# Gated linear attention, then a routed top-six expert layer with norm

A Trainium2 kernel in raw Bass, and a series of changes to it. Each change is traced through the code, then its result is given.

The kernel runs eight tiles of 128 tokens through gated linear attention, a residual norm and top-6 routing, scatters the rows to expert slots in DRAM, and then runs 32 pairs of experts, a shared expert and a final norm. Each engine has its own program: `run_tiles` calls a `tile_step` that works on several tiles at once, from `i + 2` (projections) down to `i - 2` (routing). Buffers such as `xT`, `xTd`, `tA` and `QK` are single and are handed over by counting semaphores or by the issue order inside one engine. The sync queue loads inputs and weights, keeps a ring of expert weights and gathers the slots; the gpsimd engine clears buffers, forms decay coefficients and issues the indirect scatters. No scheduler orders the work: only the semaphore waits and each engine's program order do.

## The inputs

The reference program's inputs, by name, type and shape:

~~~text
L0_attn_x: float32 [2, 512, 256]
L0_attn_Wq: float32 [256, 256]
L0_attn_Wk: float32 [256, 256]
L0_attn_Wv: float32 [256, 256]
L0_attn_Wg1: float32 [256, 16]
L0_attn_Wg2: float32 [16, 256]
L0_attn_bg2: float32 [256]
L0_attn_Wgate: float32 [256, 256]
L0_attn_norm_w: float32 [16]
L0_attn_Wo: float32 [256, 256]
L0_ffn_gate_w: float32 [64, 256]
L0_ffn_gate_up_proj: float32 [64, 256, 192]
L0_ffn_down_proj: float32 [64, 96, 256]
L0_ffn_shared_gate_w: float32 [192, 256]
L0_ffn_shared_up_w: float32 [192, 256]
L0_ffn_shared_down_w: float32 [256, 192]
~~~

## The kernel

This version passes the check below. Parts that the changes do not touch are left out, as marked.

~~~python
from contextlib import ExitStack
import numpy as np
import concourse.bass as bass
import concourse.mybir as mybir
F32 = mybir.dt.float32
U32 = mybir.dt.uint32
I32 = mybir.dt.int32
ALU = mybir.AluOpType
ACT = mybir.ActivationFunctionType
AX = mybir.AxisListType
P = 128
B, L, HID = 2, 512, 256
T = B * L
NT = T // P
TPB = L // P
KC = HID // P
H, D = 16, 16
C = 64
LOWR = 16
GLN = 16.0
EPS = 1e-5
E, K, CAP = 64, 6, 64
I = 96
SI = 192
SM = SI // I
NP = E // 2
ROW = HID + 3 * K
WCOL, ICOL, DCOL = HID, HID + K, HID + 2 * K
NOWHERE = 8192
RING = 12
GXR = 6
HEAD, TAIL = 4, 6
RING_FIRST, RING_END = HEAD - 2, NP - TAIL + 1
FIRST = RING_FIRST + RING
EXTRA = NP - RING_END
C_ID, C_BLK, C_TRI, C_ONE, C_CAUS, C_SCAN, C_EI, C_D, C_ECOL, C_PAR, C_EPS, C_END = np.cumsum(
# ... lines 37 to 53 left out
def alive(m, n):
    return not isinstance(m, int) or 0 <= m < n
def weight_place(p):
    return p if p < FIRST else RING_FIRST + (p - RING_FIRST) % RING if p < RING_END else p - RING_END + FIRST
def first(m):
    return isinstance(m, int) and m == 0
def build(nc, consts, x, Wq, Wk, Wv, Wg1, Wg2, bg2, Wgate, norm_w, Wo, gate_w, gup, down, sg_w, su_w, sd_w, out):
    slots = nc.dram_tensor("slot_rows", [E * CAP, ROW], F32, kind="Internal").ap()
    parts = nc.dram_tensor("choice_rows", [T * K, HID], F32, kind="Internal").ap()
    x_rows = x.rearrange("b (t p) h -> (b t) p h", p=P)
    out_rows = out.rearrange("b (t p) h -> (b t) p h", p=P)
    with ExitStack() as ctx:
        def sb(name, shape, dt=F32):
            return ctx.enter_context(nc.sbuf_tensor(name, shape, dt))
        def ps(name, shape):
            return ctx.enter_context(nc.psum_tensor(name, shape, F32))
        def sem(name):
            return ctx.enter_context(nc.semaphore(name))
# ... lines 72 to 116 left out
        EQ = sb("EQ", [P, KC * P])
        EK = sb("EK", [P, KC * P])
# ... lines 119 to 185 left out
        SC = ps("SC", [P, 4, 4 * C])
        SCb = SC[:, :, :].rearrange("p (b u) n -> p b (u n)", b=2)
        OG = VO
        XTb, GUb, DNb = (tA, tB), (QK, VO), (PX, X7)
        HTb = (SC[:, 0, :], SC[:, 2, :])
        SHb = (QK, tB)
        SDb = CSb = (SC[:, 0, :], SC[:, 2, :])
        s = {}
        for n in ("cst w_low w_val w_gate w_qk raw nw xall fill zero pre prefilled wo_ready low1 "
                  "rawT rawE xTp xT lowp low Vp V zp qk absd expd lnd gk Dc ex ab kh qh kbd khTp Kt sc am fc Pp T0 T1 U "
                  "og sq sigm qbd ms msl rs sgt on of oTp oT Wop y mv vs vl rst x1 x1Tp x1T x1c x1Tc lgp lg mx ix nmx es idx oh "
                  "sel wr cum acc pm pos sf slot xrow rec "
                  "xtp xt gu sig hid hTp hT dn ev wd dsel dest "
                  "sgp sil shh sdp base hsum csp bnf mvf vfl rsf res").split():
            s[n] = sem("s_" + n)
# ... lines 201 to 203 left out
        d_gx = [sem(f"d_gx{k}") for k in range(GXR)]
        d_put = [sem(f"d_put{k}") for k in range(GXR)]
        d_cin = [sem(f"d_cin{m}") for m in range(NT)]
        d_out = sem("d_out")
        EARLY = range(0, 5)
        LATE = range(5, NT)
        NRAW = 5 * 16
        def half(m, par, per):
            return (m + (1 if par else 2)) * (per // 2)
        def run_tiles(eng, body):
            for i in range(-2, 2):
                body(i, i % 2)
            with eng.Fori(1, NT // 2 - 1) as h:
                body(h * 2, 0)
                body(h * 2 + 1, 1)
            for i in range(NT - 2, NT + 2):
                body(i, i % 2)
# ... lines 221 to 228 left out
        def run_shared(eng, body, tiles):
            for m in range(tiles.start, tiles.stop + 1):
                body(m, m < tiles.stop, m > tiles.start)
        def slot_loads(k, h):
            return h * (16 * RING // GXR) + (k // GXR + 1) * 16
        def put_done(k, h):
            return h * (16 * RING // GXR) + (k // GXR + 2) * 16
        def weight_loads(k, h):
            return h * 32 + ((k - RING_FIRST) // RING + 1) * 32 if RING_FIRST <= k < RING_END else 32
        block = ctx.enter_context(nc.Block())
        @block.sync
        def _(sp):
            def load_x(m, par):
                sp.dma_start(x_in[par][:, :], x_rows[m]).then_inc(d_xin[par], 16)
            sp.dma_start(cst[:, :], consts).then_inc(s["cst"], 16)
            load_x(0, 0)
            load_x(1, 1)
            def load_weight(t, w, n):
                sp.dma_start(t[:, :, :], w.rearrange("(c p) n -> p c n", p=P)).then_inc(s[n], 16)
            load_weight(wg1, Wg1, "w_low")
            load_weight(wv, Wv, "w_val")
            load_weight(wg, Wgate, "w_gate")
            sp.dma_start(wg2[0:LOWR, :], Wg2).then_inc(s["w_gate"], 16)
            sp.dma_start(wg2[LOWR:LOWR + 1, :], bg2.rearrange("(a n) -> a n", a=1)).then_inc(s["w_gate"], 16)
            load_weight(wq, Wq, "w_qk")
            load_weight(wk, Wk, "w_qk")
            sp.wait_ge(s["xTp"], 1)
            load_x(2, 0)
            sp.dma_start(x_all[:, :, :], x_rows.rearrange("t p h -> p t h")).then_inc(s["xall"], 16)
            for h in range(P // D):
                sp.dma_start(nw_col[h * D:(h + 1) * D, :], norm_w.rearrange("(d a) -> d a", a=1)).then_inc(s["nw"], 16)
            sp.wait_ge(s["xTp"], 2)
            load_x(3, 1)
            sp.wait_ge(s["fill"], 2)
            sp.dma_start(slots.rearrange("(p a) n -> p a n", p=P),
                          filler[:, 0:1, :].to_broadcast([P, E * CAP // P, ROW])).then_inc(s["prefilled"], 16)
            def load_weights(q):
                at = weight_place(q)
                sp.dma_start(wgu_r[:, at, :, :], gup[2 * q:2 * q + 2].rearrange("e (c p) n -> p (e c) n", p=P))\
                    .then_inc(d_w[at], 16)
                sp.dma_start(wdn_r[0:I, at, :, :], down[2 * q:2 * q + 2].rearrange("e p n -> p e n")).then_inc(d_w[at], 16)
            def load_slots(p):
                sp.dma_start(gx[:, p % GXR, :], slots[p * P:(p + 1) * P]).then_inc(d_gx[p % GXR], 16)
            for m in range(4, NT + 3):
                if m < NT:
                    sp.wait_ge(s["xTp"], m - 1)
                    load_x(m, m % 2)
                else:
                    sp.wait_ge(s["y"], m - 5)
                for q in range(2 * m - 8, 2 * m - 6):
                    load_weights(q)
            sp.wait_ge(s["og"], NT)
            for q in range(RING_END, NP):
                load_weights(q)
            for par in range(2):
                sp.wait_ge(d_scat[par], half(NT - 2 + par, par, K * 16))
            for p in range(GXR):
                load_slots(p)
            q = FIRST
            for p in range(GXR, NP):
                sp.wait_ge(s["xtp"], p - GXR + 1)
                sp.wait_ge(s["dsel"], p - GXR + 1)
                load_slots(p)
                if q < RING_END and (q - FIRST) * 5 <= (p - FIRST + GXR) * 3:
                    sp.wait_ge(s["dn"], q - RING + 1)
                    load_weights(q)
                    q += 1
            for k in range(GXR):
                sp.wait_ge(d_put[k], 16 * (1 + len(range(k, NP, GXR))))
            for m in range(NT):
                sp.dma_start(cin[m], parts[m * P * K:(m + 1) * P * K].rearrange("(p k) h -> p (k h)", k=K))\
                    .then_inc(d_cin[m], 16)
            for m in range(NT):
                sp.wait_ge(s["res"], m + 1)
                sp.dma_start(out_rows[m], res[m]).then_inc(d_out, 16)
            sp.wait_ge(d_out, 16 * NT)
        @block.gpsimd
        def _(pool):
            pool.memset(filler[:, :, :], 0.0).then_inc(s["fill"], 1)
            pool.wait_ge(s["fill"], 1)
            pool.memset(filler[:, :, ICOL:ICOL + K], -1.0).then_inc(s["fill"], 1)
            pool.memset(zeros[:, :], 0.0).then_inc(s["zero"], 1)
            for b in range(2):
                pool.memset(Vbd[b][:, :, :], 0.0).then_inc(s["pre"], 1)
                pool.memset(Vz[b][:, :, :], 0.0).then_inc(s["pre"], 1)
            pool.memset(Qbd[:, :, :, :], 0.0).then_inc(s["pre"], 1)
            pool.memset(Am[:, :, :, :], 0.0).then_inc(s["pre"], 1)
            pool.memset(fb[1][:, :], 1.0).then_inc(s["pre"], 1)
            pool.memset(sel_acc[:, :], 0.0).then_inc(s["pre"], 1)
            pool.memset(low[:, :], 1.0).then_inc(s["low1"], 1)
            for b in range(B):
                pool.memset(Sst[:, b * (TPB + 1), :], 0.0).then_inc(s["pre"], 1)
            pool.wait_ge(s["zero"], 1)
            pool.wait_ge(s["prefilled"], 16)
            for k in range(GXR):
                a, b = k * T // P // GXR, (k + 1) * T // P // GXR
                pool.dma_start(parts.rearrange("(p a) n -> p a n", p=P)[:, a * K:b * K, :].rearrange("p (a b) n -> p a (b n)", b=3),
                               zeros[:, :].unsqueeze(1).to_broadcast([P, (b - a) * K // 3, 3 * HID])).then_inc(d_put[k], 16)
            def coefficients(m, par):
                pool.wait_ge(s["ab"], m + 1)
                if alive(m - 2, NT):
                    pool.wait_ge(s["T1"], m - 1)
                pool.nop(nofuse=True)
                for c in range(2):
                    a = fa[par][:, :].rearrange("p (g c) -> p c g", c=2)[:, c, :]
                    b = (fb[par] if c else fb[1 - par])[:, :].rearrange("p (g c) -> p c g", c=2)[:, 1 - c, :]
                    pool.tensor_tensor(fc[par][:, c, :], a, b, ALU.mult).then_inc(s["fc"], 1)
            def dispatch(m, par):
                pool.wait_ge(s["xrow"], m + 1)
                pool.wait_ge(s["wr"], m + 1)
                pool.wait_ge(s["slot"], m + 1)
                pool.nop(nofuse=True)
                for k in range(K):
                    pool.indirect_dma_start(slots, bass.IndirectOffsetOnAxis(ap=slot_u[par][:, k:k + 1], axis=0),
                                            rows[par][:, :], None, bounds_check=last_slot,
                                            oob_is_err=False).then_inc(d_scat[par], 16)
            def tile_step(i, par):
                if alive(i + 1, NT):
                    coefficients(i + 1, 1 - par)
                if alive(i - 2, NT):
                    dispatch(i - 2, par)
            last_slot, last_part = pool.to_reg(E * CAP - 1), pool.to_reg(T * K - 1)
            run_tiles(pool, tile_step)
            for k in range(GXR):
                pool.wait_ge(d_put[k], 16)
            def put(p, k, h):
                if k >= 2:
                    q = (k - 2) % GXR
                    pool.wait_ge(s["dest"], p - 1)
                    pool.wait_ge(s["ev"], p - 1)
                    pool.nop(nofuse=True)
                    pool.indirect_dma_start(parts, bass.IndirectOffsetOnAxis(ap=dest[q][:, :], axis=0),
                                            eo[q][:, :], None, bounds_check=last_part, oob_is_err=False)\
                        .then_inc(d_put[q], 16)
            run_pairs(pool, put)
        @block.tensor
        def _(pe):
            def mm(o, a, b, start, stop=True):
                return pe.matmul(o, a, b, start=start, stop=stop, skip_group_check=True)
            def t_weights():
                pe.wait_ge(s["raw"], NRAW)
                for c in range(KC):
                    pe.transpose(SCb[:, 0, c * E:(c + 1) * E], raw_g[:, c * P:(c + 1) * P], ident[0:E, 0:E])
# ... lines 372 to 377 left out
                    for c in range(KC):
                        last = pe.transpose(X7[0:I, m * HID + c * P:m * HID + (c + 1) * P],
                                            raw_d[:, c, m * I:(m + 1) * I], ident)
                last.then_inc(s["rawT"], 1)
            def t_x(m, par):
                if first(m):
                    pe.wait_ge(s["cst"], 16)
                pe.wait_ge(d_xin[par], half(m, par, 16))
                if alive(m - 3, NT):
                    pe.wait_ge(s["y"], m - 2)
                for c in range(KC):
                    last = pe.transpose(tA[:, c * P:(c + 1) * P], x_in[par][:, c * P:(c + 1) * P], ident)
                last.then_inc(s["xTp"], 1)
            def t_k(m, par):
                pe.wait_ge(s["kh"], m + 1)
                pe.wait_ge(s["qh"], m + 1)
                for c in range(KC):
                    last = pe.transpose(QK[:, c * P:(c + 1) * P], Kh[:, c, :], ident)
                last.then_inc(s["khTp"], 1)
# ... lines 397 to 414 left out
            def low_rank(m, par):
                pe.wait_ge(s["xT"], m + 1)
                if first(m):
                    pe.wait_ge(s["w_low"], 16)
                if alive(m - 1, NT):
                    pe.wait_ge(s["kh"], m)
# ... lines 421 to 423 left out
                last.then_inc(s["lowp"], 1)
            def values(m, par):
                if first(m):
                    pe.wait_ge(s["w_val"], 16)
                if alive(m - 2, NT):
                    pe.wait_ge(s["on"], m - 1)
                for a in range(2):
                    for c in range(KC):
                        last = mm(VO[:, a * HID:(a + 1) * HID], xTd[:, 2 * c + a, :, :].rearrange("p h t -> p (h t)"),
                                  wv[:, c, :], c == 0, c == KC - 1)
                last.then_inc(s["Vp"], 1)
            def output_gate(m, par):
                if alive(m - 1, NT):
                    pe.wait_ge(s["sgt"], m)
                if first(m):
                    pe.wait_ge(s["w_gate"], 3 * 16)
                for c in range(KC):
                    mm(tB[:, HID:2 * HID], xT[:, c, :], wg[:, c, :], c == 0, c == KC - 1)
            def decay_in(m, par):
                pe.wait_ge(s["low"], m + 1)
                for g in range(KC):
                    last = mm(tB[:, g * P:(g + 1) * P], wg2[:, g * P:(g + 1) * P], low[:, :], False)
                last.then_inc(s["zp"], 1)
            def queries_keys(m, par):
                if first(m):
                    pe.wait_ge(s["w_qk"], 2 * 16)
                else:
                    pe.wait_ge(s["Kt"], m)
                for w, o in ((wq, 0), (wk, HID)):
                    for g in range(KC):
                        for c in range(KC):
                            last = mm(QK[:, o + g * P:o + (g + 1) * P], w[:, c, g * P:(g + 1) * P],
                                      xT[:, c, :], c == 0, c == KC - 1)
                last.then_inc(s["qk"], 1)
            def out_proj(m, par):
                pe.wait_ge(s["oT"], m + 1)
                if first(m):
                    pe.wait_ge(s["wo_ready"], 2)
                for c in range(KC):
                    last = mm(tA[:, 0:HID], oT[:, c, :], wo[:, c, :], c == 0, c == KC - 1)
                last.then_inc(s["Wop"], 1)
# ... lines 465 to 475 left out
            def t_x1(m, par):
                pe.wait_ge(s["x1"], m + 1)
                for c in range(KC):
                    last = pe.transpose(X7[:, c * P:(c + 1) * P], x1s[par][:, c * P:(c + 1) * P], ident)
                last.then_inc(s["x1Tp"], 1)
# ... lines 481 to 505 left out
            def logits(m, par):
                pe.wait_ge(s["x1T"], m + 1)
                if alive(m - 1, NT):
                    pe.wait_ge(s["lg"], m)
                for c in range(KC):
                    last = mm(X7[:, HID:HID + E], x1T[:, c, :], gwT[:, c, :], c == 0, c == KC - 1)
                last.then_inc(s["lgp"], 1)
# ... lines 513 to 537 left out
            def tile_step(i, par):
                now, nxt, prev = alive(i, NT), alive(i + 1, NT), alive(i - 1, NT)
                start, end = isinstance(i, int) and i == -1, isinstance(i, int) and i >= NT - 1
                if now:
                    state(i, par)
                if start:
                    t_weights()
                if nxt and not start:
                    values(i + 1, 1 - par)
                if prev:
                    out_proj(i - 1, 1 - par)
                if nxt:
                    queries_keys(i + 1, 1 - par)
                if start:
                    values(i + 1, 1 - par)
                if alive(i + 2, NT):
                    t_x(i + 2, par)
                if now:
                    attend(i, par)
                    attend_state(i, par)
                if alive(i - 2, NT):
                    count(i - 2, par)
                if prev:
                    t_x1(i - 1, 1 - par)
                if alive(i + 2, NT):
                    low_rank(i + 2, par)
                    output_gate(i + 2, par)
                if nxt:
                    scores(i + 1, 1 - par)
                if alive(i + 2, NT):
                    decay_in(i + 2, par)
                if nxt:
                    t_k(i + 1, 1 - par)
                if prev and end:
                    logits(i - 1, 1 - par)
                if now:
                    t_o(i, par)
                if prev and not end:
                    logits(i - 1, 1 - par)
                if end and i == NT:
                    shared_step(0, True, False)
# ... lines 579 to 581 left out
            def pair_step(p, k, h):
                if alive(p, NP):
                    pe.wait_ge(d_gx[k % GXR], slot_loads(k, h))
                    if alive(p - 2, NP):
                        pe.wait_ge(s["xt"], p - 1)
# ... lines 587 to 591 left out
                if alive(p - 2, NP):
                    if k == 2:
                        pe.wait_ge(s["base"], EARLY.stop)
                    pe.wait_ge(s["hid"], p - 1)
                    pe.transpose(HTb[k % 2][0:I, 0:P], hid[:, k % 2, :], ident).then_inc(s["hTp"], 1)
                if alive(p - 1, NP):
                    q, r = (k - 1) % 2, weight_place(k - 1)
# ... lines 599 to 618 left out
            for m in range(NT):
# ... lines 620 to 624 left out
                for k in range(K // 2):
                    mm(CSb[m % 2], ident, half_sum[m % 2][:, k * HID:(k + 1) * HID], k == 0, False)
                mm(CSb[m % 2], ident, base[:, m, :], False).then_inc(s["csp"], 1)
        @block.scalar
        def _(act):
            act.preload_act_table_set("natural_log_exp_and_others")
            def copy(o, i):
                return act.activation(o, i, ACT.Copy)
            def gate_in(m, par):
                act.wait_ge(s["og"], m + 1)
                act.activation(sq[:, :], OG[:, 0:HID], ACT.Square).then_inc(s["sq"], 1)
# ... lines 636 to 640 left out
            def ev_x(m, par):
                act.wait_ge(s["xTp"], m + 1)
                copy(xT[:, :, :].rearrange("p c t -> p (c t)"), tA[:, 0:256])
                copy(xTd[:, :, :, :], tA[:, 0:256].rearrange("p (u t) -> p u t", t=C).unsqueeze(2)
                     .to_broadcast([P, KC * 2, 2, C])).then_inc(s["xT"], 1)
            def ev_k(m, par):
                act.wait_ge(s["khTp"], m + 1)
                copy(Kt[:, :], QK[:, 0:HID]).then_inc(s["Kt"], 1)
            def ev_o(m, par):
                act.wait_ge(s["oTp"], m + 1)
                copy(oT[:, :, :].rearrange("p c t -> p (c t)"), tA[:, 256:512]).then_inc(s["oT"], 1)
            def ev_low(m, par):
                act.wait_ge(s["lowp"], m + 1)
                copy(low[0:LOWR, :], QK[0:LOWR, HID:HID + P]).then_inc(s["low"], 1)
            def ev_v(m, par):
                act.wait_ge(s["Vp"], m + 1)
                v = VO[:, :].rearrange("p (u n) -> p u n", n=2 * D)
                for h in range(2):
                    copy(Vbd[par][h * C:(h + 1) * C, :, h * D:(h + 1) * D], v[h * C:(h + 1) * C, :, h * D:(h + 1) * D])
                for c in range(2):
                    last = copy(Vz[par][c * C:(c + 1) * C, c, :], VO[c * C:(c + 1) * C, c * HID:(c + 1) * HID])
                last.then_inc(s["V"], 1)
            def soft(m, par):
                act.wait_ge(s["zp"], m + 1)
                act.activation(z_abs[:, :], tB[:, :], ACT.Abs).then_inc(s["absd"], 1)
                act.wait_ge(s["absd"], m + 1)
                act.activation(z_exp[:, :], z_abs[:, :], ACT.Exp, scale=-1.0).then_inc(s["expd"], 1)
                act.wait_ge(s["expd"], m + 1)
                if alive(m - 1, NT):
                    act.wait_ge(s["gk"], m)
                act.activation(z_ln[:, :], z_exp[:, :], ACT.Ln, bias=ones[:, 0:1]).then_inc(s["lnd"], 1)
            def ln_std(m, par):
                act.wait_ge(s["mv"], m + 1)
                act.activation(dev2[:, :], y[:, :], ACT.Square, bias=nmean[:, :], accum_out=vsum[:, :]).then_inc(s["vs"], 1)
                act.wait_ge(s["vs"], m + 1)
                act.activation(v_ln[:, :], vsum[:, :], ACT.Ln, bias=eps_col, scale=1.0 / HID).then_inc(s["vl"], 1)
                act.wait_ge(s["vl"], m + 1)
                act.activation(rstd[:, :], v_ln[:, :], ACT.Exp, scale=-0.5).then_inc(s["rst"], 1)
            def decays(m, par):
                act.wait_ge(s["gk"], m + 1)
                act.activation(sigm[:, :], lsg[:, HID:2 * HID], ACT.Exp).then_inc(s["sigm"], 1)
                act.wait_ge(s["Dc"], m + 1)
                d = Dc[:, :, :].rearrange("p u s -> p (u s)")
                act.activation(EQ[:, :], d, ACT.Exp, scale=1.0 / GLN)
                act.activation(EK[:, :], d, ACT.Exp, scale=-1.0 / GLN).then_inc(s["ex"], 1)
                if alive(m - 1, NT):
                    act.wait_ge(s["fc"], 2 * m)
                act.activation(fa[par][:, :], gk[:, :, 0], ACT.Exp, scale=1.0 / GLN)
                act.activation(fb[par][:, :], Dc[:, :, C - 1], ACT.Exp, scale=1.0 / GLN).then_inc(s["ab"], 1)
            def ev_x1(m, par):
                act.wait_ge(s["x1Tp"], m + 1)
                if alive(m - 1, NT):
                    act.wait_ge(s["x1Tc"], m)
                copy(x1T[:, :, :].rearrange("p c t -> p (c t)"), X7[:, 0:256]).then_inc(s["x1T"], 1)
            def keep_x1(m, par):
                act.wait_ge(s["x1"], m + 1)
                act.nop(nofuse=True)
                copy(x1_all[:, bass.ds(m, 1), :].rearrange("p a h -> p (a h)"), x1s[par][:, :]).then_inc(s["x1c"], 1)
# ... lines 699 to 703 left out
            def fill_rows(m, par):
                act.wait_ge(s["x1c"], m + 1)
                if alive(m - 2, NT):
                    act.wait_ge(d_scat[par], half(m - 2, par, K * 16))
                act.nop(nofuse=True)
                copy(rows[par][:, 0:HID], x1_all[:, bass.ds(m, 1), :].rearrange("p a h -> p (a h)")).then_inc(s["xrow"], 1)
            def ev_logits(m, par):
                act.wait_ge(s["lgp"], m + 1)
                copy(lg[:, :], X7[:, HID:HID + E]).then_inc(s["lg"], 1)
            def spread_q(m, par):
                act.wait_ge(s["qh"], m + 1)
                for j in range(4):
                    r = slice(32 * j, 32 * j + 32)
                    last = copy(Qbd[r, :, j, :], Qh[par][r, :, :].rearrange("p g (c t) -> p (g c) t", c=2))
                last.then_inc(s["qbd"], 1)
            def softmax(m, par):
                act.wait_ge(s["nmx"], m + 1)
                act.activation(e64[:, :], lg[:, :], ACT.Exp, bias=nmx[:, :], accum_out=esum[:, :])
                act.activation(e8[:, :], mx8[:, :], ACT.Exp, bias=nmx[:, :]).then_inc(s["es"], 1)
            act.dma_start(wo[:, :, :], Wo.rearrange("(c p) n -> p c n", p=P)).then_inc(s["raw"], 16)
            act.dma_start(raw_g[:, :], gate_w).then_inc(s["raw"], 16)
            for t, w in zip(raw_s, (sg_w, su_w)):
                act.dma_start(t[:, :, :], w.rearrange("(m p) n -> p m n", p=I)).then_inc(s["raw"], 16)
            act.dma_start(raw_d[:, :, :], sd_w.rearrange("(c p) n -> p c n", p=P)).then_inc(s["raw"], 16)
            act.wait_ge(s["cst"], 16)
            act.wait_ge(s["low1"], 1)
            act.wait_ge(s["pre"], 10)
            def tile_step(i, par):
                now, nxt, prev = alive(i, NT), alive(i + 1, NT), alive(i - 1, NT)
                if prev:
                    ev_o(i - 1, 1 - par)
                if alive(i - 2, NT):
                    ev_logits(i - 2, par)
                start = isinstance(i, int) and i == -1
                if nxt:
                    soft(i + 1, 1 - par)
                    if not start:
                        ev_v(i + 1, 1 - par)
                    decays(i + 1, 1 - par)
                last, end = isinstance(i, int) and i == NT - 1, isinstance(i, int) and i >= NT
                if end:
                    softmax(i - 2, par)
                if prev:
                    ln_std(i - 1, 1 - par)
                if alive(i + 2, NT):
                    ev_x(i + 2, par)
                if last:
                    gate_in(i, par)
                if alive(i - 2, NT) and not end:
                    softmax(i - 2, par)
                if last:
                    ev_x1(i - 1, 1 - par)
                if nxt:
                    spread_q(i + 1, 1 - par)
                if now and not last:
                    gate_in(i, par)
                if alive(i + 2, NT):
                    ev_low(i + 2, par)
                if now:
                    rms(i, par)
                if alive(i - 2, NT):
                    fill_rows(i - 2, par)
                if prev:
                    keep_x1(i - 1, 1 - par)
                    if not last:
                        ev_x1(i - 1, 1 - par)
                if nxt:
                    ev_k(i + 1, 1 - par)
                if start:
                    ev_v(i + 1, 1 - par)
                if prev:
                    keep_x1T(i - 1, 1 - par)
# ... lines 776 to 785 left out
            def pair_step(p, k, h):
# ... lines 787 to 797 left out
                if alive(p - 2, NP):
                    q, r = k % 2, (k - 2) % GXR
                    act.wait_ge(s["dn"], p - 1)
                    act.wait_ge(s["wd"], p - 1)
                    act.wait_ge(d_put[r], put_done(k - 2 - GXR, h))
                    act.activation(eo[r][:, :], DNb[q][:, 0:HID], ACT.Copy, scale=wsel[:, r:r + 1]).then_inc(s["ev"], 1)
            run_pairs(act, pair_step)
# ... lines 805 to 814 left out
        def _(dve):
            dve.wait_ge(s["cst"], 16)
            dve.wait_ge(s["pre"], 10)
            def keep_weights():
                dve.wait_ge(s["rawT"], 1)
                dve.tensor_copy(gwT[:, :, :].rearrange("p c e -> p (c e)"), SCb[:, 0, 0:KC * E]).then_inc(s["rawE"], 1)
                for n, bank in enumerate((SCb[:, 1, :], PX)):
                    dve.tensor_copy(sT[n][:, :, :].rearrange("p c i -> p (c i)"), bank[:, 0:KC * SI]).then_inc(s["rawE"], 1)
                dve.tensor_copy(sdT[:, :, :].rearrange("p m h -> p (m h)"), X7[0:I, :]).then_inc(s["rawE"], 1)
            def scale_wo():
                dve.wait_ge(s["raw"], NRAW)
                dve.wait_ge(s["nw"], 16 * (P // D))
                for c in range(KC):
                    dve.tensor_scalar(wo[:, c, :], wo[:, c, :], nw_col[:, 0:1], None, ALU.mult).then_inc(s["wo_ready"], 1)
            def squares(m, par):
                dve.wait_ge(s["sq"], m + 1)
                dve.tensor_reduce(ms[:, :], sq[:, :].rearrange("p (h d) -> p h d", d=D), AX.X, ALU.add).then_inc(s["ms"], 1)
            def gated(m, par):
                dve.wait_ge(s["rs"], m + 1)
                dve.tensor_tensor(on[:, :].rearrange("p (h d) -> p h d", d=D),
                                  OG[:, 0:HID].rearrange("p (h d) -> p h d", d=D),
                                  rs[:, :].unsqueeze(2).to_broadcast([P, H, D]), ALU.mult).then_inc(s["on"], 1)
                dve.wait_ge(s["on"], m + 1)
                dve.tensor_tensor(of[:, :], on[:, :], sgate[par][:, :], ALU.mult).then_inc(s["of"], 1)
            def causal(m, par):
                dve.wait_ge(s["sc"], m + 1)
                dve.nop(nofuse=True)
                dve.copy_predicated(Am[:, :, :, :], caus.unsqueeze(1).unsqueeze(1).to_broadcast([P, 4, 4, C]),
                                    SC[:, :, :].rearrange("p u (j t) -> p u j t", t=C)).then_inc(s["am"], 1)
            def post_sum(m, par):
                if first(m):
                    dve.wait_ge(s["xall"], 16)
                dve.wait_ge(s["Wop"], m + 1)
                dve.scalar_tensor_tensor(y[:, :], tA[:, 0:HID], 1.0, x_all[:, bass.ds(m, 1), :].rearrange("p a h -> p (a h)"),
                                         ALU.mult, ALU.add, accum_out=ysum[:, :]).then_inc(s["y"], 1)
            def post_mean(m, par):
                dve.wait_ge(s["y"], m + 1)
                dve.tensor_scalar(nmean[:, :], ysum[:, :], -1.0 / HID, None, ALU.mult).then_inc(s["mv"], 1)
            def post_norm(m, par):
                dve.wait_ge(s["rst"], m + 1)
                if alive(m - 2, NT):
                    dve.wait_ge(s["x1c"], m - 1)
                dve.tensor_scalar(x1s[par][:, :], y[:, :], nmean[:, :], rstd[:, :], ALU.add, ALU.mult)\
                    .then_inc(s["x1"], 1)
            def queried_state(m, par, c):
                slot = m + m // TPB
                src = Umid[:, :, :] if c else Sst[:, bass.ds(slot, 1), :].rearrange("p a (g n) -> p (a g) n", g=KC)
                if c:
                    dve.wait_ge(s["U"], 2 * m + 1)
                else:
                    dve.wait_ge(s["fc"], 2 * m + 2)
                    if alive(m - 1, NT):
                        dve.wait_ge(s["U"], 2 * m)
                        dve.wait_ge(s["og"], m)
                for g in range(KC):
                    last = dve.scalar_tensor_tensor(Tst[c][:, g, :], src[:, g, :], fc[par][:, c, g:g + 1], blk,
                                                    ALU.mult, ALU.mult)
                last.then_inc(s[f"T{c}"], 1)
            def closing_state(m, par, c):
                slot = m + m // TPB + 1
                dst = Sst[:, bass.ds(slot, 1), :].rearrange("p a (g n) -> p (a g) n", g=KC) if c else Umid[:, :, :]
                dve.wait_ge(s[f"T{c}"], m + 1)
                dve.wait_ge(s["Pp"], m + 1)
                dve.tensor_tensor(dst, PX[:, :].rearrange("p (g c n) -> p g c n", g=KC, c=2)[:, :, c, :],
                                  Tst[c][:, :, :], ALU.add).then_inc(s["U"], 1)
            def log_sigmoid(m, par):
                dve.wait_ge(s["lnd"], m + 1)
                dve.scalar_tensor_tensor(lsg[:, :], tB[:, :], 0.0, z_ln[:, :], ALU.min, ALU.subtract).then_inc(s["gk"], 1)
            def decay(m, par):
                dve.wait_ge(s["gk"], m + 1)
                dve.tensor_tensor_scan(Dc[:, :, :].rearrange("p u s -> p (u s)"), lsg[:, 0:HID], scan_keep, 0.0,
                                       ALU.add, ALU.mult).then_inc(s["Dc"], 1)
            def silu_gate(m, par):
                dve.wait_ge(s["sigm"], m + 1)
                dve.tensor_tensor(sgate[par][:, :], tB[:, HID:2 * HID], sigm[:, :], ALU.mult).then_inc(s["sgt"], 1)
            def decayed(m, par):
                dve.wait_ge(s["qk"], m + 1)
                dve.wait_ge(s["ex"], m + 1)
                dve.tensor_tensor(Kh[:, :, :].rearrange("p g t -> p (g t)"), QK[:, HID:2 * HID], EK[:, :], ALU.mult)\
                    .then_inc(s["kh"], 1)
                dve.scalar_tensor_tensor(Qh[par][:, :, :].rearrange("p g t -> p (g t)"), QK[:, 0:HID], D ** -0.5,
                                         EQ[:, :], ALU.mult, ALU.mult).then_inc(s["qh"], 1)
                dve.wait_ge(s["kh"], m + 1)
                for h in range(2):
                    last = dve.tensor_scalar(Kbd[:, :, h, :], Kh[:, :, :].rearrange("p g (c t) -> p (g c) t", c=2),
                                             cst[:, C_PAR + h:C_PAR + h + 1], None, ALU.mult)
                last.then_inc(s["kbd"], 1)
            def top8(m, par):
                dve.wait_ge(s["lg"], m + 1)
                dve.nop(nofuse=True)
                dve.max(mx8[:, :], lg[:, :]).then_inc(s["mx"], 1)
            def top8_index(m, par):
                dve.wait_ge(s["mx"], m + 1)
                dve.tensor_scalar(nmx[:, :], mx8[:, 0:1], -1.0, None, ALU.mult).then_inc(s["nmx"], 1)
                dve.max_index(ix8[:, :], mx8[:, :], lg[:, :]).then_inc(s["ix"], 1)
            def index_as_float(m, par):
                dve.wait_ge(s["ix"], m + 1)
                dve.tensor_copy(idx_f[:, :], ix8[:, 0:K]).then_inc(s["idx"], 1)
            def one_hot(m, par):
                dve.wait_ge(s["idx"], m + 1)
                dve.tensor_tensor(oh[:, :, :], eiota.unsqueeze(1).to_broadcast([P, K, E]),
                                  idx_f[:, :].unsqueeze(2).to_broadcast([P, K, E]), ALU.is_equal).then_inc(s["oh"], 1)
            def selection(m, par):
                dve.wait_ge(s["oh"], m + 1)
                dve.tensor_reduce(sel[:, :], oh[:, :, :].rearrange("p k e -> p e k"), AX.X, ALU.add).then_inc(s["sel"], 1)
            def place(m, par):
                dve.wait_ge(s["es"], m + 1)
                dve.reciprocal(erec[:, :], esum[:, :]).then_inc(s["rec"], 1)
                dve.wait_ge(s["cum"], m + 1)
                dve.tensor_tensor(pm[:, :, :], PX[:, 0:E].unsqueeze(1).to_broadcast([P, K, E]), oh[:, :, :],
                                  ALU.mult).then_inc(s["pm"], 1)
                dve.tensor_tensor(sel_acc[:, :], sel_acc[:, :], sel[:, :], ALU.add).then_inc(s["acc"], 1)
                dve.wait_ge(s["rec"], m + 1)
                if alive(m - 2, NT):
                    dve.wait_ge(d_scat[par], half(m - 2, par, K * 16))
                dve.tensor_scalar(rows[par][:, WCOL:WCOL + K], e8[:, 0:K], erec[:, :], None, ALU.mult)
                dve.tensor_copy(rows[par][:, ICOL:ICOL + K], idx_f[:, :])
                dve.tensor_copy(rows[par][:, DCOL:DCOL + K], cst[:, bass.ds(C_D + m * K, K)]).then_inc(s["wr"], 1)
                dve.wait_ge(s["pm"], m + 1)
                dve.tensor_reduce(pos[:, :], pm[:, :, :], AX.X, ALU.add).then_inc(s["pos"], 1)
            def place_end(m, par):
                dve.wait_ge(s["pos"], m + 1)
                dve.tensor_scalar(over[:, :], pos[:, :], CAP - 0.5, float(NOWHERE), ALU.is_ge, ALU.mult)
                dve.scalar_tensor_tensor(slot_f[:, :], idx_f[:, :], float(CAP), pos[:, :], ALU.mult, ALU.add).then_inc(s["sf"], 1)
                dve.wait_ge(s["sf"], m + 1)
                dve.tensor_tensor(slot_u[par][:, :], slot_f[:, :], over[:, :], ALU.add).then_inc(s["slot"], 1)
            def tile_step(i, par):
                now, nxt, prev = alive(i, NT), alive(i + 1, NT), alive(i - 1, NT)
                late = alive(i - 2, NT)
                start, last, after = (isinstance(i, int) and i == n for n in (-1, NT - 1, NT))
                if now:
                    queried_state(i, par, 0)
                if late:
                    top8(i - 2, par)
                if now:
                    closing_state(i, par, 0)
                if late:
                    top8_index(i - 2, par)
                if now:
                    queried_state(i, par, 1)
                if late:
                    index_as_float(i - 2, par)
                if now:
                    closing_state(i, par, 1)
                if last:
                    post_sum(i - 1, 1 - par)
                if nxt:
                    log_sigmoid(i + 1, 1 - par)
                if late:
                    one_hot(i - 2, par)
                if last:
                    post_mean(i - 1, 1 - par)
                if nxt:
                    decay(i + 1, 1 - par)
                if late:
                    selection(i - 2, par)
                if prev and not last:
                    post_sum(i - 1, 1 - par)
                    post_mean(i - 1, 1 - par)
                if start:
                    keep_weights()
                if nxt:
                    silu_gate(i + 1, 1 - par)
                    decayed(i + 1, 1 - par)
                if last:
                    squares(i, par)
                if prev and not after:
                    post_norm(i - 1, 1 - par)
                if late:
                    place(i - 2, par)
                if now and not last:
                    squares(i, par)
                if late:
                    place_end(i - 2, par)
                if after:
                    post_norm(i - 1, 1 - par)
                if now:
                    gated(i, par)
                if nxt:
                    causal(i + 1, 1 - par)
                if start:
                    scale_wo()
# ... lines 997 to 1010 left out
            def pair_step(p, k, h):
                if alive(p, NP):
                    r = k % GXR
                    dve.wait_ge(d_gx[r], slot_loads(k, h))
                    dve.wait_ge(d_put[r], put_done(k - GXR, h))
                    ecol = cst[:, bass.ds(C_ECOL + p, 1)]
                    dve.scalar_tensor_tensor(junk[:, :], gx[:, r, ICOL:ICOL + K], ecol, gx[:, r, WCOL:WCOL + K],
# ... lines 1018 to 1045 left out
            def norm(m):
                dve.wait_ge(s["rsf"], m + 1)
                dve.tensor_scalar(res[m], CSb[m % 2], mvf[:, 0:1], rstdf[:, :], ALU.subtract, ALU.mult)\
                    .then_inc(s["res"], 1)
# ... lines 1050 to 1056 left out
_INS = ["L0_attn_x", "L0_attn_Wq", "L0_attn_Wk", "L0_attn_Wv", "L0_attn_Wg1", "L0_attn_Wg2", "L0_attn_bg2",
        "L0_attn_Wgate", "L0_attn_norm_w", "L0_attn_Wo", "L0_ffn_gate_w", "L0_ffn_gate_up_proj", "L0_ffn_down_proj",
        "L0_ffn_shared_gate_w", "L0_ffn_shared_up_w", "L0_ffn_shared_down_w"]
def kernel(**inputs):
# ... lines 1061 to 1064 left out
    args = [nc.dram_tensor("consts", arrays["consts"].shape, F32, kind="ExternalInput").ap()]
    for name in _INS:
        a = np.ascontiguousarray(inputs[name])
        arrays[f"in_{name}"] = a
        args.append(nc.dram_tensor(f"in_{name}", a.shape, mybir.dt.from_np(a.dtype), kind="ExternalInput").ap())
    args.append(nc.dram_tensor("result", (B, L, HID), F32, kind="ExternalOutput").ap())
# ... lines 1071 to 1074 left out
~~~

## The check

Each version is built for the chip and then run in the instruction-level simulator with its race detector on. The run must end, and the outputs must be finite and agree with the reference within bounds. A version can fail by a data race (a PSUM bank conflict among them), a semaphore race, a deadlock, NaN or inf, wrong values, a read of memory that it has not written, or a refusal by the build. The simulator fills memory that was never written with NaN and refuses most reads of bytes that still belong to an earlier tile.

## Change 1, to the kernel above

~~~diff
--- before.py
+++ after.py
@@ -548,8 +548,6 @@
                     out_proj(i - 1, 1 - par)
                 if nxt:
                     queries_keys(i + 1, 1 - par)
-                if start:
-                    values(i + 1, 1 - par)
                 if alive(i + 2, NT):
                     t_x(i + 2, par)
                 if now:
@@ -568,6 +566,8 @@
                     decay_in(i + 2, par)
                 if nxt:
                     t_k(i + 1, 1 - par)
+                if start:
+                    values(i + 1, 1 - par)
                 if prev and end:
                     logits(i - 1, 1 - par)
                 if now:
@@ -740,22 +740,18 @@
                     if not start:
                         ev_v(i + 1, 1 - par)
                     decays(i + 1, 1 - par)
-                last, end = isinstance(i, int) and i == NT - 1, isinstance(i, int) and i >= NT
+                end = isinstance(i, int) and i >= NT
                 if end:
                     softmax(i - 2, par)
                 if prev:
                     ln_std(i - 1, 1 - par)
                 if alive(i + 2, NT):
                     ev_x(i + 2, par)
-                if last:
-                    gate_in(i, par)
                 if alive(i - 2, NT) and not end:
                     softmax(i - 2, par)
-                if last:
-                    ev_x1(i - 1, 1 - par)
                 if nxt:
                     spread_q(i + 1, 1 - par)
-                if now and not last:
+                if now:
                     gate_in(i, par)
                 if alive(i + 2, NT):
                     ev_low(i + 2, par)
@@ -765,8 +761,7 @@
                     fill_rows(i - 2, par)
                 if prev:
                     keep_x1(i - 1, 1 - par)
-                    if not last:
-                        ev_x1(i - 1, 1 - par)
+                    ev_x1(i - 1, 1 - par)
                 if nxt:
                     ev_k(i + 1, 1 - par)
                 if start:
@@ -941,52 +936,48 @@
             def tile_step(i, par):
                 now, nxt, prev = alive(i, NT), alive(i + 1, NT), alive(i - 1, NT)
                 late = alive(i - 2, NT)
-                start, last, after = (isinstance(i, int) and i == n for n in (-1, NT - 1, NT))
+                start, end = isinstance(i, int) and i == -1, isinstance(i, int) and i == NT
+                if late:
+                    top8(i - 2, par)
                 if now:
                     queried_state(i, par, 0)
                 if late:
-                    top8(i - 2, par)
+                    top8_index(i - 2, par)
                 if now:
                     closing_state(i, par, 0)
                 if late:
-                    top8_index(i - 2, par)
+                    index_as_float(i - 2, par)
                 if now:
                     queried_state(i, par, 1)
                 if late:
-                    index_as_float(i - 2, par)
+                    one_hot(i - 2, par)
                 if now:
                     closing_state(i, par, 1)
-                if last:
+                if late:
+                    selection(i - 2, par)
+                if nxt:
+                    log_sigmoid(i + 1, 1 - par)
+                if prev:
                     post_sum(i - 1, 1 - par)
                 if nxt:
-                    log_sigmoid(i + 1, 1 - par)
-                if late:
-                    one_hot(i - 2, par)
-                if last:
-                    post_mean(i - 1, 1 - par)
-                if nxt:
                     decay(i + 1, 1 - par)
-                if late:
-                    selection(i - 2, par)
-                if prev and not last:
-                    post_sum(i - 1, 1 - par)
+                if prev:
                     post_mean(i - 1, 1 - par)
                 if start:
                     keep_weights()
                 if nxt:
                     silu_gate(i + 1, 1 - par)
+                if prev and not end:
+                    post_norm(i - 1, 1 - par)
+                if nxt:
                     decayed(i + 1, 1 - par)
-                if last:
-                    squares(i, par)
-                if prev and not after:
-                    post_norm(i - 1, 1 - par)
                 if late:
                     place(i - 2, par)
-                if now and not last:
+                if now:
                     squares(i, par)
                 if late:
                     place_end(i - 2, par)
-                if after:
+                if prev and end:
                     post_norm(i - 1, 1 - par)
                 if now:
                     gated(i, par)
~~~

The change moves the first tile's `values` on the tensor engine to after `t_k`, drops the last-tile special order on the scalar engine, and reorders `tile_step` on the vector engine. Two things are to be checked: whether `logits`, `ev_x1` and `squares` of the last tiles wait on each other without a cycle, and whether `xTd` still holds tile 0 when `values(0)` reads it.

At step 7 the tensor engine runs `t_x1(6)`, then `logits(6)`, then `t_o(7)`, because `end` holds there. `logits(6)` needs `x1T` at 7 from `ev_x1(6)`, which needs `x1Tp` from `t_x1(6)`, which needs `x1` at 7 from `post_norm(6)`. On the vector engine `post_norm(6)` and `place(5)` now stand ahead of `squares(7)`. They use `rst` from `ln_std(6)` and `es` from `softmax(5)`, both ahead of `gate_in(7)` on the scalar engine. No link returns to `t_o(7)`, so these waits form no circle.

`xTd` is one buffer. `ev_x(m)` overwrites it once `xTp` reaches `m + 1` and waits for no reader; for tile 0, only the place of `values(0)` before the next `t_x` protects it. At step -1 the order is now `queries_keys(0)`, `t_x(1)`, `low_rank(1)`, and, after `t_k(0)`, `values(0)`.

`t_x(1)` raises `xTp` to 2, `ev_x(1)` writes tile 1 into `xTd`, and `low_rank(1)` waits for `xT` at 2. `values(0)` follows that wait, so its read is ordered, but the data are tile 1's. Tile 0 gets the values of tile 1, and its outputs are wrong.

Verdict: it gives wrong values.

Result: the version gave wrong values.

~~~text
output 0 (2, 512, 256): relative error 4.555e-01 (under 2e-2 is asked for); farthest at (0, 41, 176): 0.7304137945175171 for -4.510353088378906
~~~

## Change 2, to the kernel above

~~~diff
--- before.py
+++ after.py
@@ -191,7 +191,7 @@
         SHb = (QK, tB)
         SDb = CSb = (SC[:, 0, :], SC[:, 2, :])
         s = {}
-        for n in ("cst w_low w_val w_gate w_qk raw nw xall fill zero pre prefilled wo_ready low1 "
+        for n in ("ident cst w_low w_val w_gate w_qk raw nw xall fill zero pre prefilled wo_ready low1 "
                   "rawT rawE xTp xT lowp low Vp V zp qk absd expd lnd gk Dc ex ab kh qh kbd khTp Kt sc am fc Pp T0 T1 U "
                   "og sq sigm qbd ms msl rs sgt on of oTp oT Wop y mv vs vl rst x1 x1Tp x1T x1c x1Tc lgp lg mx ix nmx es idx oh "
                   "sel wr cum acc pm pos sf slot xrow rec "
@@ -240,18 +240,19 @@
         def _(sp):
             def load_x(m, par):
                 sp.dma_start(x_in[par][:, :], x_rows[m]).then_inc(d_xin[par], 16)
-            sp.dma_start(cst[:, :], consts).then_inc(s["cst"], 16)
-            load_x(0, 0)
-            load_x(1, 1)
             def load_weight(t, w, n):
                 sp.dma_start(t[:, :, :], w.rearrange("(c p) n -> p c n", p=P)).then_inc(s[n], 16)
+            sp.dma_start(ident, consts[:, C_ID:C_ID + P]).then_inc(s["ident"], 16)
+            load_x(0, 0)
             load_weight(wg1, Wg1, "w_low")
-            load_weight(wv, Wv, "w_val")
             load_weight(wg, Wgate, "w_gate")
             sp.dma_start(wg2[0:LOWR, :], Wg2).then_inc(s["w_gate"], 16)
             sp.dma_start(wg2[LOWR:LOWR + 1, :], bg2.rearrange("(a n) -> a n", a=1)).then_inc(s["w_gate"], 16)
+            sp.dma_start(cst[:, C_ID + P:C_END], consts[:, C_ID + P:C_END]).then_inc(s["cst"], 16)
             load_weight(wq, Wq, "w_qk")
             load_weight(wk, Wk, "w_qk")
+            load_weight(wv, Wv, "w_val")
+            load_x(1, 1)
             sp.wait_ge(s["xTp"], 1)
             load_x(2, 0)
             sp.dma_start(x_all[:, :, :], x_rows.rearrange("t p h -> p t h")).then_inc(s["xall"], 16)
@@ -289,7 +290,7 @@
                 sp.wait_ge(s["xtp"], p - GXR + 1)
                 sp.wait_ge(s["dsel"], p - GXR + 1)
                 load_slots(p)
-                if q < RING_END and (q - FIRST) * 5 <= (p - FIRST + GXR) * 3:
+                if q < RING_END and p >= FIRST - 3 + (q - FIRST) * 3 // 2:
                     sp.wait_ge(s["dn"], q - RING + 1)
                     load_weights(q)
                     q += 1
@@ -304,6 +305,7 @@
             sp.wait_ge(d_out, 16 * NT)
         @block.gpsimd
         def _(pool):
+            pool.memset(low[:, :], 1.0).then_inc(s["low1"], 1)
             pool.memset(filler[:, :, :], 0.0).then_inc(s["fill"], 1)
             pool.wait_ge(s["fill"], 1)
             pool.memset(filler[:, :, ICOL:ICOL + K], -1.0).then_inc(s["fill"], 1)
@@ -315,15 +317,15 @@
             pool.memset(Am[:, :, :, :], 0.0).then_inc(s["pre"], 1)
             pool.memset(fb[1][:, :], 1.0).then_inc(s["pre"], 1)
             pool.memset(sel_acc[:, :], 0.0).then_inc(s["pre"], 1)
-            pool.memset(low[:, :], 1.0).then_inc(s["low1"], 1)
             for b in range(B):
                 pool.memset(Sst[:, b * (TPB + 1), :], 0.0).then_inc(s["pre"], 1)
-            pool.wait_ge(s["zero"], 1)
-            pool.wait_ge(s["prefilled"], 16)
-            for k in range(GXR):
-                a, b = k * T // P // GXR, (k + 1) * T // P // GXR
-                pool.dma_start(parts.rearrange("(p a) n -> p a n", p=P)[:, a * K:b * K, :].rearrange("p (a b) n -> p a (b n)", b=3),
-                               zeros[:, :].unsqueeze(1).to_broadcast([P, (b - a) * K // 3, 3 * HID])).then_inc(d_put[k], 16)
+            def fill_choice_rows():
+                pool.wait_ge(s["zero"], 1)
+                pool.wait_ge(s["prefilled"], 16)
+                for k in range(GXR):
+                    a, b = k * T // P // GXR, (k + 1) * T // P // GXR
+                    pool.dma_start(parts.rearrange("(p a) n -> p a n", p=P)[:, a * K:b * K, :].rearrange("p (a b) n -> p a (b n)", b=3),
+                                   zeros[:, :].unsqueeze(1).to_broadcast([P, (b - a) * K // 3, 3 * HID])).then_inc(d_put[k], 16)
             def coefficients(m, par):
                 pool.wait_ge(s["ab"], m + 1)
                 if alive(m - 2, NT):
@@ -345,6 +347,8 @@
             def tile_step(i, par):
                 if alive(i + 1, NT):
                     coefficients(i + 1, 1 - par)
+                if first(i):
+                    fill_choice_rows()
                 if alive(i - 2, NT):
                     dispatch(i - 2, par)
             last_slot, last_part = pool.to_reg(E * CAP - 1), pool.to_reg(T * K - 1)
@@ -381,7 +385,7 @@
                 last.then_inc(s["rawT"], 1)
             def t_x(m, par):
                 if first(m):
-                    pe.wait_ge(s["cst"], 16)
+                    pe.wait_ge(s["ident"], 16)
                 pe.wait_ge(d_xin[par], half(m, par, 16))
                 if alive(m - 3, NT):
                     pe.wait_ge(s["y"], m - 2)
@@ -651,6 +655,8 @@
                 copy(oT[:, :, :].rearrange("p c t -> p (c t)"), tA[:, 256:512]).then_inc(s["oT"], 1)
             def ev_low(m, par):
                 act.wait_ge(s["lowp"], m + 1)
+                if first(m):
+                    act.wait_ge(s["low1"], 1)
                 copy(low[0:LOWR, :], QK[0:LOWR, HID:HID + P]).then_inc(s["low"], 1)
             def ev_v(m, par):
                 act.wait_ge(s["Vp"], m + 1)
@@ -668,6 +674,8 @@
                 act.wait_ge(s["expd"], m + 1)
                 if alive(m - 1, NT):
                     act.wait_ge(s["gk"], m)
+                if first(m):
+                    act.wait_ge(s["cst"], 16)
                 act.activation(z_ln[:, :], z_exp[:, :], ACT.Ln, bias=ones[:, 0:1]).then_inc(s["lnd"], 1)
             def ln_std(m, par):
                 act.wait_ge(s["mv"], m + 1)
@@ -720,14 +728,12 @@
                 act.wait_ge(s["nmx"], m + 1)
                 act.activation(e64[:, :], lg[:, :], ACT.Exp, bias=nmx[:, :], accum_out=esum[:, :])
                 act.activation(e8[:, :], mx8[:, :], ACT.Exp, bias=nmx[:, :]).then_inc(s["es"], 1)
-            act.dma_start(wo[:, :, :], Wo.rearrange("(c p) n -> p c n", p=P)).then_inc(s["raw"], 16)
+            act.wait_ge(s["ident"], 16)
             act.dma_start(raw_g[:, :], gate_w).then_inc(s["raw"], 16)
             for t, w in zip(raw_s, (sg_w, su_w)):
                 act.dma_start(t[:, :, :], w.rearrange("(m p) n -> p m n", p=I)).then_inc(s["raw"], 16)
             act.dma_start(raw_d[:, :, :], sd_w.rearrange("(c p) n -> p c n", p=P)).then_inc(s["raw"], 16)
-            act.wait_ge(s["cst"], 16)
-            act.wait_ge(s["low1"], 1)
-            act.wait_ge(s["pre"], 10)
+            act.dma_start(wo[:, :, :], Wo.rearrange("(c p) n -> p c n", p=P)).then_inc(s["raw"], 16)
             def tile_step(i, par):
                 now, nxt, prev = alive(i, NT), alive(i + 1, NT), alive(i - 1, NT)
                 if prev:
~~~

The change splits the `cst` load, reorders start-up loads, moves the zero fill of `parts` into the tile loop, repaces ring reloads and replaces the scalar engine's opening waits. Two things are to be checked: whether that engine's first writes to `Vbd`, `Vz`, `Qbd` and `fb` follow the memsets counted by `pre`, and whether each `load_weights(q)` is issued before the pair needing it can block.

`pre` is raised ten times: two `Vbd`, two `Vz`, `Qbd`, `Am`, `fb[1]`, `sel_acc` and two slices of `Sst`. The vector engine's prologue still holds `dve.wait_ge(s["pre"], 10)`. Up to the end of `soft(0)` the scalar engine's printed compute instructions write only `xT`, `xTd`, `low`, `z_abs`, `z_exp` and `z_ln`; `low` has its own `low1` wait and `ones` its own `cst` wait. `decays(0)` begins with `gk` at 1, raised by `log_sigmoid(0)` behind the `pre` wait. The writes of `fb`, `Qbd` (`spread_q`), `Vbd` and `Vz` (`ev_v`) all come after it in step -1.

The ring reloads run from `q` = 14 to 26. The new test admits them at `p = 11 + (q - 14) * 3 // 2`, from 11 to 29, so all thirteen are issued before `p` passes 31. Each waits for `dn` at `q - 11`, which names pair `q - 12`; slots through pair `p`, at least nine further, are already requested. The `xtp` and `dsel` waits ahead of it name pair `p - 6`, which is 5 for `q` = 14 and 23 for `q` = 26, always below `q`. No wait needs the weights still to be loaded.

Verdict: it passes the check.

Result: the version passed the check.

## Change 3, on top of change 2

~~~diff
--- before.py
+++ after.py
@@ -191,7 +191,7 @@
         SHb = (QK, tB)
         SDb = CSb = (SC[:, 0, :], SC[:, 2, :])
         s = {}
-        for n in ("ident cst w_low w_val w_gate w_qk raw nw xall fill zero pre prefilled wo_ready low1 "
+        for n in ("ident cst w_low w_val w_gate w_qk w_out raw nw xall fill zero pre prefilled wo_ready low1 "
                   "rawT rawE xTp xT lowp low Vp V zp qk absd expd lnd gk Dc ex ab kh qh kbd khTp Kt sc am fc Pp T0 T1 U "
                   "og sq sigm qbd ms msl rs sgt on of oTp oT Wop y mv vs vl rst x1 x1Tp x1T x1c x1Tc lgp lg mx ix nmx es idx oh "
                   "sel wr cum acc pm pos sf slot xrow rec "
@@ -207,7 +207,7 @@
         d_out = sem("d_out")
         EARLY = range(0, 5)
         LATE = range(5, NT)
-        NRAW = 5 * 16
+        NRAW = 4 * 16
         def half(m, par, per):
             return (m + (1 if par else 2)) * (per // 2)
         def run_tiles(eng, body):
@@ -251,8 +251,13 @@
             sp.dma_start(cst[:, C_ID + P:C_END], consts[:, C_ID + P:C_END]).then_inc(s["cst"], 16)
             load_weight(wq, Wq, "w_qk")
             load_weight(wk, Wk, "w_qk")
+            sp.dma_start(raw_g[:, :], gate_w).then_inc(s["raw"], 16)
+            for t, w in zip(raw_s, (sg_w, su_w)):
+                sp.dma_start(t[:, :, :], w.rearrange("(m p) n -> p m n", p=I)).then_inc(s["raw"], 16)
+            sp.dma_start(raw_d[:, :, :], sd_w.rearrange("(c p) n -> p c n", p=P)).then_inc(s["raw"], 16)
             load_weight(wv, Wv, "w_val")
             load_x(1, 1)
+            load_weight(wo, Wo, "w_out")
             sp.wait_ge(s["xTp"], 1)
             load_x(2, 0)
             sp.dma_start(x_all[:, :, :], x_rows.rearrange("t p h -> p t h")).then_inc(s["xall"], 16)
@@ -686,6 +691,8 @@
                 act.activation(rstd[:, :], v_ln[:, :], ACT.Exp, scale=-0.5).then_inc(s["rst"], 1)
             def decays(m, par):
                 act.wait_ge(s["gk"], m + 1)
+                if first(m):
+                    act.wait_ge(s["pre"], 10)
                 act.activation(sigm[:, :], lsg[:, HID:2 * HID], ACT.Exp).then_inc(s["sigm"], 1)
                 act.wait_ge(s["Dc"], m + 1)
                 d = Dc[:, :, :].rearrange("p u s -> p (u s)")
@@ -728,12 +735,6 @@
                 act.wait_ge(s["nmx"], m + 1)
                 act.activation(e64[:, :], lg[:, :], ACT.Exp, bias=nmx[:, :], accum_out=esum[:, :])
                 act.activation(e8[:, :], mx8[:, :], ACT.Exp, bias=nmx[:, :]).then_inc(s["es"], 1)
-            act.wait_ge(s["ident"], 16)
-            act.dma_start(raw_g[:, :], gate_w).then_inc(s["raw"], 16)
-            for t, w in zip(raw_s, (sg_w, su_w)):
-                act.dma_start(t[:, :, :], w.rearrange("(m p) n -> p m n", p=I)).then_inc(s["raw"], 16)
-            act.dma_start(raw_d[:, :, :], sd_w.rearrange("(c p) n -> p c n", p=P)).then_inc(s["raw"], 16)
-            act.dma_start(wo[:, :, :], Wo.rearrange("(c p) n -> p c n", p=P)).then_inc(s["raw"], 16)
             def tile_step(i, par):
                 now, nxt, prev = alive(i, NT), alive(i + 1, NT), alive(i - 1, NT)
                 if prev:
~~~

The change moves the raw weight loads and the `wo` load from the scalar engine's queue to the sync queue, counts `wo` on `w_out`, lowers `NRAW`, and adds a `pre` wait in `decays`. Two things are to be checked: whether `raw` at `NRAW` shows `raw_g`, `raw_s` and `raw_d` landed before `t_weights`, and whether the waits in `scale_wo` cover the load of `wo`.

`raw` is now raised by four loads on the sync queue: `raw_g`, two of `raw_s`, and `raw_d`. Each adds 16, so the total is 64, and `NRAW` is 4 * 16. `t_weights` waits for `raw` at 64, a count that exists only when all four have fully landed. They are issued before the queue's first wait, `sp.wait_ge(s["xTp"], 1)`, so nothing can hold them back.

`scale_wo` waits for `raw` at 64 and for `nw` at 16 * 8 = 128; neither is `w_out`, and `raw` counts loads issued before that of `wo`. The eight `nw_col` loads are issued on the same queue after `wo`. Each covers 16 partitions, and `wo` covers 128, so every one of these loads runs on all 16 DMA engines.

The Trainium skill's page "DMA: Bandwidth & Descriptors" states that an engine's semaphore increment lands only after every earlier write of that engine. `nw` at 128 needs increments from all 16 engines, each behind its share of `wo`. The multiplication of `wo` therefore follows its load. The added `pre` wait rests on memsets that wait for no other engine.

Verdict: it passes the check.

Result: the version passed the check.

## Change 4, to the kernel above

~~~diff
--- before.py
+++ after.py
@@ -747,15 +747,11 @@
                     ln_std(i - 1, 1 - par)
                 if alive(i + 2, NT):
                     ev_x(i + 2, par)
-                if last:
-                    gate_in(i, par)
                 if alive(i - 2, NT) and not end:
                     softmax(i - 2, par)
-                if last:
-                    ev_x1(i - 1, 1 - par)
                 if nxt:
                     spread_q(i + 1, 1 - par)
-                if now and not last:
+                if now:
                     gate_in(i, par)
                 if alive(i + 2, NT):
                     ev_low(i + 2, par)
@@ -765,8 +761,7 @@
                     fill_rows(i - 2, par)
                 if prev:
                     keep_x1(i - 1, 1 - par)
-                    if not last:
-                        ev_x1(i - 1, 1 - par)
+                    ev_x1(i - 1, 1 - par)
                 if nxt:
                     ev_k(i + 1, 1 - par)
                 if start:
~~~

The change removes the last tile's special order on the scalar engine, so `gate_in` and `ev_x1` run there at the same place as for other tiles. Two things are to be checked: whether no wait ahead of `gate_in(NT - 1)` depends on the vector engine passing `squares(NT - 1)`, and whether `logits(NT - 2)` gets its `x1T` count without `ev_x1` needing the later `t_o(NT - 1)`.

In step 7 the scalar engine now runs `ev_o(6)`, `ev_logits(5)`, `ln_std(6)`, `softmax(5)` and then `gate_in(7)`. `ln_std(6)` waits for `mv` at 7 from `post_mean(6)`, and `softmax(5)` for `nmx` at 6 from `top8_index(5)`. In the vector engine's `tile_step` both stand ahead of `squares(7)`, as do `queried_state` and `closing_state` of tile 7. `ev_o(6)` and `ev_logits(5)` use results of tensor step 6. So `gate_in(7)` is reached while the vector engine is still at or before `squares(7)`, and its `sq` increment releases that wait.

`logits(6)` stands ahead of `t_o(7)` on the tensor engine and needs `x1T` at 7. `ev_x1(6)` needs `x1Tp` at 7 from `t_x1(6)`, issued earlier on that engine. `t_x1(6)` and `keep_x1(6)` need `x1` at 7 from `post_norm(6)`, which follows `squares(7)` and takes `rst` from `ln_std(6)`, already past. `fill_rows(5)` needs `x1c` at 6 from step 6 and `d_scat[1]` at 192, the scatters of tiles 1 and 3. None of these is raised by `t_o(7)`, so `logits(6)` gets its count.

Verdict: it passes the check.

Result: the version passed the check.

## Change 5, on top of change 3

~~~diff
--- before.py
+++ after.py
@@ -829,7 +829,7 @@
                     dve.tensor_copy(sT[n][:, :, :].rearrange("p c i -> p (c i)"), bank[:, 0:KC * SI]).then_inc(s["rawE"], 1)
                 dve.tensor_copy(sdT[:, :, :].rearrange("p m h -> p (m h)"), X7[0:I, :]).then_inc(s["rawE"], 1)
             def scale_wo():
-                dve.wait_ge(s["raw"], NRAW)
+                dve.wait_ge(s["w_out"], 16)
                 dve.wait_ge(s["nw"], 16 * (P // D))
                 for c in range(KC):
                     dve.tensor_scalar(wo[:, c, :], wo[:, c, :], nw_col[:, 0:1], None, ALU.mult).then_inc(s["wo_ready"], 1)
~~~

The change makes `scale_wo` wait for `w_out` to reach 16 in place of `raw` reaching `NRAW`. Two things are to be checked: whether `w_out` at 16 shows that the whole load of `wo` has landed, and whether every reader of `raw_g`, `raw_s` and `raw_d` is ordered after their loads without the `raw` wait in `scale_wo`.

`w_out` is raised by one line, `load_weight(wo, Wo, "w_out")`, a single load that adds 16. The destination is the whole of `wo`, and no other load shares the semaphore. A count of 16 therefore means that each of the load's 16 increments has arrived, so all of its data have landed. The load is issued before the sync queue's first wait and cannot be held up by `scale_wo`. The other operand, `nw_col`, keeps its wait for `nw` at 16 * 8. `out_proj(0)` still waits for `wo_ready` at 2, one increment for each of the `KC` multiplications.

`raw_g` and `raw_d` are read by the transposes in `t_weights`, which opens with `pe.wait_ge(s["raw"], NRAW)`. Four loads of 16, two of them for `raw_s`, make exactly 64, so that wait covers all three names. The vector engine does not read them in `scale_wo`, whose operands are `wo` and `nw_col`. It takes the transposed results in `keep_weights`, behind `rawT` at 1, which the last transpose of `t_weights` raises. `keep_weights` also precedes `scale_wo` in step -1. No reader loses its order when the `raw` wait goes.

Verdict: it passes the check.

Result: the version passed the check.

## Change 6, on top of change 2

~~~diff
--- before.py
+++ after.py
@@ -385,7 +385,7 @@
                 last.then_inc(s["rawT"], 1)
             def t_x(m, par):
                 if first(m):
-                    pe.wait_ge(s["ident"], 16)
+                    pe.wait_ge(s["cst"], 16)
                 pe.wait_ge(d_xin[par], half(m, par, 16))
                 if alive(m - 3, NT):
                     pe.wait_ge(s["y"], m - 2)
@@ -686,6 +686,8 @@
                 act.activation(rstd[:, :], v_ln[:, :], ACT.Exp, scale=-0.5).then_inc(s["rst"], 1)
             def decays(m, par):
                 act.wait_ge(s["gk"], m + 1)
+                if first(m):
+                    act.wait_ge(s["pre"], 10)
                 act.activation(sigm[:, :], lsg[:, HID:2 * HID], ACT.Exp).then_inc(s["sigm"], 1)
                 act.wait_ge(s["Dc"], m + 1)
                 d = Dc[:, :, :].rearrange("p u s -> p (u s)")
~~~

The change makes the first `t_x` wait on `cst` in place of `ident`, and adds a wait for `pre` to reach 10 in the first `decays`. Two things are to be checked: whether `cst` at 16 shows that the `ident` columns read by `t_x(0)` have landed, and whether `pre` reaches 10 without any step that depends on `decays(0)`.

In the version it starts from, `ident` is filled by the first load on the sync queue, and `cst` is raised by a later load on the same queue that fills only `cst[:, C_ID + P:C_END]`. Both cover 128 partitions, so each is spread over all 16 DMA engines. The Trainium skill's page "DMA: Bandwidth & Descriptors" says that a semaphore increment lands only after every earlier write of its engine. `cst` at 16 needs one increment from each of the 16 engines, and each stands behind that engine's share of `ident`. The identity columns are therefore in place for `t_x(0)`. The `cst` load is issued before the queue's first wait, so the count arrives.

`pre` is raised by ten memsets on the gpsimd engine: four for `Vbd` and `Vz`, then `Qbd`, `Am`, `fb[1]`, `sel_acc`, and two for `Sst`. The only wait ahead of them is `pool.wait_ge(s["fill"], 1)`, met by that engine's own memset. The gpsimd engine's first wait on the scalar engine is for `ab` in `coefficients(0)`, which comes after all ten. Besides, `gk` at 1 already stands behind the vector engine's own `pre` wait, so `decays(0)` passes.

Verdict: it passes the check.

Result: the version passed the check.

## Change 7, on top of change 6

~~~diff
--- before.py
+++ after.py
@@ -385,7 +385,7 @@
                 last.then_inc(s["rawT"], 1)
             def t_x(m, par):
                 if first(m):
-                    pe.wait_ge(s["cst"], 16)
+                    pe.wait_ge(s["ident"], 16)
                 pe.wait_ge(d_xin[par], half(m, par, 16))
                 if alive(m - 3, NT):
                     pe.wait_ge(s["y"], m - 2)
~~~

The change makes the first `t_x` wait for `ident` to reach 16 in place of `cst`. Two things are to be checked: whether the load counted by `ident` fills all the columns that the transposes in `t_x(0)` read, and whether every tensor-engine read of the other `cst` columns is ordered after the `cst` load by some remaining wait.

`sp.dma_start(ident, consts[:, C_ID:C_ID + P])` writes the whole `ident` view and is the only load that raises `ident`. Its 16 increments mean that all of it has landed. The transposes of `t_x(0)` take `x_in[0]` and `ident`, and `x_in[0]` has its own wait, `d_xin[0]` at `half(0, 0, 16)` = 16. No other columns of `cst` enter those instructions, and the load is the first on its queue, so the wait is met.

The remaining columns are counted on `cst`, for which the vector engine waits before any work. `decayed(0)` on that engine raises `kh` to 1. On the tensor engine `low_rank(1)` waits for `kh` at 1, in step -1, so everything issued from there on stands behind the `cst` load.

Ahead of it the printed matrix products, `output_gate(0)`, `decay_in(0)`, `queries_keys(0)` and `values(0)`, read `xT`, `xTd`, `low` and the weights `wg`, `wg2`, `wq`, `wk` and `wv`, each behind its own wait. The printed transposes, in `t_weights` and `t_x(1)`, read no part of `cst` but `ident`, which the first wait already covers.

Verdict: it passes the check.

Result: the version passed the check.
